# A change to a kernel

A Trainium2 kernel in raw Bass. Each change is traced through the code before it is run; then its result is given, and at the end why.

## The inputs

From the reference program:

~~~python
kernel_name = 'mk_early_fusion_embed_d1_tok_img1024_r4_a88a71'
~~~

The reference program's inputs, by name, type and shape:

~~~text
x: float32 [8, 64, 256, 4]
x_txt: int32 [8, 128]
L0_tok_Wq_w: float32 [64, 64]
L0_tok_Wq_b: float32 [64]
L0_tok_Wk_w: float32 [64, 64]
L0_tok_Wk_b: float32 [64]
L0_tok_Wv_w: float32 [64, 64]
L0_tok_Wv_b: float32 [64]
L0_tok_w_bias: float32 [256, 256]
L0_tok_out_w: float32 [256, 256]
L0_tok_out_b: float32 [256]
L0_tok_ln_g: float32 [256]
L0_tok_ln_b: float32 [256]
L0_tok_local_mask: bool [256, 256]
L0_txt_W_E: float32 [50257, 256]
L0_attn_Wq: float32 [256, 256]
L0_attn_bq: float32 [256]
L0_attn_Wk: float32 [256, 256]
L0_attn_bk: float32 [256]
L0_attn_Wv: float32 [256, 256]
L0_attn_bv: float32 [256]
L0_attn_Wo: float32 [256, 256]
L0_attn_bo: float32 [256]
L0_attn_emb_rel_k: float32 [1, 9, 16]
L0_attn_emb_rel_v: float32 [1, 9, 16]
L0_ffn_Wg: float32 [8, 256, 256]
L0_ffn_Wu: float32 [8, 256, 256]
L0_ffn_Wd: float32 [8, 256, 256]
L0_ffn_Wr: float32 [256, 8]
L0_ffn_temperature: float32 [1]
~~~

## The kernel

This version passes the check below. Parts that the changes do not touch are left out, as marked.

~~~python
from contextlib import ExitStack
import numpy as np
import concourse.bass as bass
from concourse import mybir
F32 = mybir.dt.float32
F32R = mybir.dt.float32r
BF16 = mybir.dt.bfloat16
I32 = mybir.dt.int32
U8 = mybir.dt.uint8
ALU = mybir.AluOpType
ACT = mybir.ActivationFunctionType
AX = mybir.AxisListType.X
P = 128
NB = 8
F, L, H = 64, 256, 4
E = H * F
KT = E // P
TXT = 128
T = L + TXT
TT = T // P
IT = L // P
AH, AD = 16, 16
WIN = 4
NJ = 2 * WIN + 1
NE = 8
FI = 256
FT = FI // P
SLOTS = 6
G8 = P // AD
NEG = 2
Q_PART = [0, 0, 1, 0, 2, 1]
K_PART = [0, 1, 0, 2, 0, 1]
BL = 64
BS = 32
WD_ = BL + 2 * WIN
ROW = WD_ * AH
BT = P
WB = BT + 2 * WIN
ROWB = WB * AH
RJ = NJ * AH
HH = AH // KT
HJ = NJ * HH
BPITCH = BL * ROW + BL * AH
LEAD = 8192
BAND = LEAD + (T // BL) * BPITCH + 8192
PAD = WIN
TP = T + 2 * PAD
GRP = 4
PTS = 6
VC = AD + 1
EPS = 1e-5
ITEMS = AH * TT // 2
WINS = P // BL
N_LOADS = (9, 4, 10 + 3 + NJ)
N_ZERO = 6
LAST_ROWS = 8
N_CONSTS = 11
N_BIAS_ROWS = 3
FILL_MIX = [("residual", 0), ("mix_in", 0), ("turn_x2", 0), ("mix_sums", 0), ("router", 1),
            ("mix_out", 0), ("router_zone", 1), ("mix_norm", 1), ("router_rank", 2),
            ("norm_stats", 2), ("router_pick", 1), ("turn_norm", 2), ("project_qk", 0),
            ("project_rel", 1), ("project_v", 15)]
FILL_MAXIMA = [0, 0, 1] * 8
WEIGHTS_MAXIMA, WEIGHTS_ATTEND = (10, 18), (2, 12)
VALUE_TILES = (2, 0, 1)
FILL_NEGATE = 3
FILL_OUT = [("turn_outputs", 3), ("turn_attn", 6), ("turn_weights", 1), ("rel_values", 1)]
R_DIST = 4
ZONE_LO = float(np.float32(0.5 - np.log(4.0 / 3.0)))
ZONE_HI = 0.5
CENTER = float(np.float32(1.0 / np.e))
class Signal:
    def __init__(self, sem, n, unit=1, first=0):
        self.sem, self.n, self.unit, self.first = sem, n, unit, first
    def at(self, b, k):
        return b * (self.n * self.unit) + k * self.unit + self.first
def fusion_block(nc, a, out):
    ctx = ExitStack()
    def sb(name, shape, dt=F32):
        return ctx.enter_context(nc.sbuf_tensor(name, shape, dt))
    def ps(name, shape, dt=F32):
        return ctx.enter_context(nc.psum_tensor(name, shape, dt))
    def sem(name):
        return ctx.enter_context(nc.semaphore(name))
    def sig(name, n, unit=1, first=0):
        return Signal(sem(name), n, unit, first)
    with ctx:
# ... lines 88 to 90 left out
        earlier = sb("earlier", [P, NE, NE])
# ... lines 92 to 110 left out
        wu_hi = sb("wu_hi", [P, NE, KT, FI], F32R)
        wu_lo = sb("wu_lo", [P, NE, KT, FI], F32R)
# ... lines 113 to 120 left out
        hid = sb("hid", [P, TT, E])
        q_st = sb("q_st", [P, AH, T], BF16)
        k_st = sb("k_st", [P, AH, T], BF16)
        v_one = sb("v_one", [P, TT, AH, VC])
        bands = sb("bands", [P, TT, WD_, AH])
        maxima_sb = sb("maxima", [P, TT, AH])
        neg_max = sb("neg_max", [AH // 2, 2, T], BF16)
        o_sb = sb("o_sb", [P, AH // GRP, T])
        res = sb("res", [P, TT, E])
        x2_hi = sb("x2_hi", [P, KT, T], F32R)
        x2_lo = sb("x2_lo", [P, KT, T], F32R)
        wgt = sb("wgt", [P, TT, NE])
        silu = sb("silu", [P, T])
        hT = sb("hT", [P, 3, T])
        stat = sb("stat", [P, TT, 6])
        mv = sb("mv", [P, TT, 2])
        rstd = sb("rstd", [P, TT])
        eps = sb("eps", [P, 1])
        neg_half = sb("neg_half", [P, 1])
        root_e = sb("root_e", [P, 1])
        one = sb("one", [P, 1])
        spare = sb("spare", [P, 4])
        ZF = 8192
        Z = sb("scratch", [P, ZF])
        def zone(start, *dims, rows=P):
            n = int(np.prod(dims))
            v = Z[0:rows, start:start + n]
            names = "abcd"[:len(dims)]
            if len(dims) > 1:
                v = v.rearrange(f"p ({' '.join(names)}) -> p {' '.join(names)}",
                                **{c: d for c, d in zip(names[1:], dims[1:])})
            return v
# ... lines 153 to 176 left out
        BAND_AT = ZF - TT * ROWB // 2
        band_t = Z[:, BAND_AT:ZF].bitcast(BF16).rearrange("p (i w h) -> p i w h", i=TT, h=AH)
        band_h = Z[:, 0:TT * ROWB // 2].bitcast(BF16).rearrange("p (i h w) -> p i h w", i=TT, h=AH)
        S = ps("S", [P, 8, 512])
        O, G, U = S[:, 3], S[:, 6], S[:, 7]
        D = S[:, 4:6]
        REL_BANKS = (O, S[:, 2])
        d_parts = nc.dram_tensor("d_parts", [6, P, KT, T], BF16, kind="Internal").ap()
        d_zero = nc.dram_tensor("d_zero", [2, AH, T], BF16, kind="Internal").ap()
        d_bias = nc.dram_tensor("d_bias", [2, P, KT], F32, kind="Internal").ap()
        d_emb = nc.dram_tensor("d_emb", [AD, NJ], F32, kind="Internal").ap()
        d_neg = nc.dram_tensor("d_neg", [2, 2, AH // 2, T], BF16, kind="Internal").ap()
        d_band_t = nc.dram_tensor("d_band_t", [T * ROWB], BF16, kind="Internal").ap()
        d_band_s = nc.dram_tensor("d_band_s", [BAND], F32, kind="Internal").ap()
        d_band_w = nc.dram_tensor("d_band_w", [BAND], F32, kind="Internal").ap()
        def dram(t, offset, *dims):
            return bass.AP(tensor=t.tensor, offset=offset, ap=[list(d) for d in dims])
# ... lines 194 to 230 left out
        win_done = sig("win_done", WINS * AH // 2)
# ... lines 232 to 238 left out
        att_dve = sig("att_dve", 2 * TT + 2 * KT)
        at_pe, at_act = sig("at_pe", 2), sig("at_act", 2)
        wo_pe = sig("wo_pe", TT)
        hid_bo = sig("hid_bo", 1)
        res_ready = sig("res_ready", TT)
        ln3 = sig("ln3", 3 * TT)
        x2_pe, x2_hi_done, x2_lo_done = sig("x2_pe", 2), sig("x2_hi_done", 2), sig("x2_lo_done", 2)
        r_pe = sig("r_pe", 1)
        r_act = sig("r_act", 3)
        R_STEPS = 24
        r_dve = sig("r_dve", R_STEPS)
        gate_pe, up_pe = sig("gate_pe", NE * FT), sig("up_pe", NE * FT)
        silu_done = sig("silu_done", NE * FT)
        h_done = sig("h_done", NE * FT)
        down_pe = sig("down_pe", 2 * NE)
        acc_done = sig("acc_done", NE * TT, first=1)
        stored = sig("stored", 1, 16, first=16)
        units = [("gate", 0), ("up", 0), ("gate", 1), ("up", 1)]
        for e in range(NE):
            if e + 1 < NE:
                units += [("gate", 2 * e + 2), ("up", 2 * e + 2)]
            units += [("down", e, 0), ("down", e, 1)]
            if e + 1 < NE:
                units += [("gate", 2 * e + 3), ("up", 2 * e + 3)]
        after = {"up": "hidden", "down": "accumulate"}
        def tiles_of(n):
            h = 2 * (n // 3)
            return (((h, 0), (h, 1)), ((h, 2), (h + 1, 2)), ((h + 1, 0), (h + 1, 1)))[n % 3]
# ... lines 267 to 271 left out
            def flush():
                while late:
                    steps.append(late.pop(0))
            def fill(n):
                for _ in range(min(n, len(left))):
                    unit = left.pop(0)
                    flush()
                    if owed and unit[0] == "down" and unit[2]:
                        steps.append(owed.pop())
                    steps.append(unit)
                    if unit[0] in after:
                        late.append((after[unit[0]],) + unit[1:])
                        seen[unit[0]] += 1
# ... lines 285 to 341 left out
        LATE_STEPS = ("residual", "turn_x2", "router", "router_zone", "router_rank", "router_pick",
                      "gate", "up", "down", "hidden", "accumulate", "store")
        def rounds(engine, parts):
            def do(step, b, f):
                part = parts.get(step[0])
                if part is not None:
                    part(f if step[0] in LATE_STEPS else b, *step[1:])
            for s in schedule(True, False):
                do(s, 0, None)
            with engine.Fori(1, NB - 1) as b:
                for s in schedule(True, True):
                    do(s, b, b - 1)
            for s in schedule(True, True, False):
                do(s, NB - 1, NB - 2)
            for s in schedule(False, True):
                do(s, None, NB - 1)
        def acc_of(parts):
            return TT * (parts // 2) + 2 * (parts % 2)
        def expert_half(n):
            return slice(n % 2 * NE // 2, (n % 2 + 1) * NE // 2)
        def later(b):
            return not isinstance(b, int) or b > 0
# ... lines 364 to 398 left out
            def load(g):
                assert len(groups[g]) == N_LOADS[g]
                with nc.allow_non_contiguous_dma(reason="small bias and embedding columns, once"):
                    for n, (dst, src) in enumerate(groups[g]):
                        if g == 0 and n == N_LOADS[0] - N_BIAS_ROWS:
                            sp.wait_ge(rows_zero, 4)
                        sp.dma_start(dst, src).then_inc(loaded[g], 16)
# ... lines 406 to 411 left out
            def load_x(b):
                sp.dma_start(x_in[0:F, :, :], a["x"][b]).then_inc(x_loaded.sem, 16)
                sp.dma_start(txt_idx[:], a["txt_t"][b]).then_inc(idx_loaded.sem, 16)
            def fetch(b):
                sp.wait_ge(mix_pe.sem, mix_pe.at(b, 7))
                sp.wait_ge(txt_loaded.sem, txt_loaded.at(b, 1))
                load_x(b + 1)
# ... lines 419 to 442 left out
            def load_experts(n, name, done):
                sp.dma_start(w_d[:, expert_half(n)], a[name][expert_half(n)].rearrange(
                    "e (k p) n -> p e k n", p=P)).then_inc(done, 16)
            def more_weights(b, n):
                sp.wait_ge(gu_low, n + 1)
                if n < 2:
                    load_experts(n, "L0_ffn_Wu", gu_loaded[2 + n])
                else:
                    load_experts(n, "L0_ffn_Wd", wd_loaded)
# ... lines 452 to 454 left out
                def part_out(n, done, k, out):
                    sp.wait_ge(done.sem, done.at(b, k))
                    sp.dma_start(d_parts[n], parts[n]
                                 ).then_inc(out.sem, 16)
                def stack(st, base, order):
                    for n in range(SLOTS):
                        sp.dma_start(
                            st[NEG + n:P:G8].rearrange("p h t -> p (h t)"),
                            d_parts[base + order[n]].rearrange("(d g) m t -> d (g m t)", d=AD)
                        ).then_inc(stacked.sem, 16)
# ... lines 465 to 505 left out
            def negate(b, half, seen):
                sp.wait_ge(neg_act.sem, neg_act.at(b, half + 1))
                sp.wait_ge(neg_dve.sem, neg_dve.at(b, half + 1))
                sp.dma_start(d_neg[half].rearrange("i h t -> h i t"), neg_max[:]
                             ).then_inc(neg_out.sem, 16)
                sp.wait_ge(neg_out.sem, neg_out.at(b, half + 1))
                sp.dma_start(q_st[0:NEG, half * AH // 2:(half + 1) * AH // 2], d_neg[half]
                             ).then_inc(neg_in[half].sem, 16)
# ... lines 514 to 529 left out
            def store(f):
                sp.wait_ge(acc_done.sem, acc_done.at(f, NE * TT))
                sp.dma_start(out[f].rearrange("(i p) e -> p i e", p=P), out_st).then_inc(stored.sem, 16)
# ... lines 533 to 537 left out
        def _(pe):
            def turn(dst, src, rows=P):
                return pe.transpose(dst, src, ident[0:rows, 0:rows])
# ... lines 541 to 590 left out
            def turned(src, ready, steps, done, b, bank=0):
                pe.wait_ge(ready.sem, ready.at(b, steps))
                for k in range(KT):
                    for i in range(TT):
                        last = turn(S[:, bank + k, i * P:(i + 1) * P], src[:, i, k * P:(k + 1) * P])
                    last.then_inc(done.sem, 1)
            def turn_norm(b):
                turned(xn, ln2, 3 * TT, xt_pe, b)
            banks = [S[:, 2], S[:, 0], S[:, 1], O]
            def project_qk(b):
                if not later(b):
                    pe.wait_ge(loaded[2], 16 * N_LOADS[2])
                    pe.wait_ge(consts, N_CONSTS)
                pe.wait_ge(xt_act.sem, xt_act.at(b, 2))
                for n, (w, m) in enumerate([(w_q, 0), (w_q, 1), (w_k, 0), (w_k, 1)]):
                    for k in range(KT):
                        mm = pe.matmul(banks[n][:, 0:T], w[:, k, m * P:(m + 1) * P], xn_t[:, k, :],
                                       start=(k == 0), stop=(k == KT - 1))
                    mm.then_inc(proj_pe.sem, 1)
            def project_rel(b):
                for i, copied in enumerate((2, 2, 4)):
                    pe.wait_ge(proj_act.sem, proj_act.at(b, copied))
                    for m in range(KT):
                        mm = pe.matmul(banks[i][:, 0:RJ], qf[:, m, i * P:(i + 1) * P],
                                       rel_k[:, m].rearrange("p j h -> p (j h)"),
                                       start=(m == 0), stop=(m == KT - 1))
                    mm.then_inc(proj_pe.sem, 1)
            def project_v(b):
                for i in range(TT):
                    pe.wait_ge(proj_act.sem, proj_act.at(b, (5, 7, 8)[i]))
                    for k in range(KT):
                        mm = pe.matmul(banks[(3 + i) % 4][:, 0:E], xn_t[:, k, i * P:(i + 1) * P],
                                       w_v[:, k, :], start=(k == 0), stop=(k == KT - 1))
                    mm.then_inc(proj_pe.sem, 1)
# ... lines 625 to 650 left out
            def weights_ready(b):
                pe.wait_ge(wd_loaded, 2 * 16)
                pe.wait_ge(gu_high, 4)
                pe.wait_ge(gu_low, 4)
            def negate(b, half, seen):
                pe.wait_ge(max_done.sem, max_done.at(b, (half + 1) * ITEMS // 2))
                if seen["down"]:
                    pe.wait_ge(acc_done.sem, acc_done.at(b - 1, acc_of(seen["down"])))
                if half:
                    pe.wait_ge(neg_dve.sem, neg_dve.at(b, half))
                for i in range(TT):
                    last = turn(S[0:AH // 2, 5, i * P:(i + 1) * P],
                                maxima_sb[:, i, half * AH // 2:(half + 1) * AH // 2])
                last.then_inc(neg_pe.sem, 1)
            def negated(b, half):
                pe.wait_ge(neg_dve.sem, neg_dve.at(b, half + 1))
# ... lines 667 to 697 left out
            def turn_outputs(b):
                pe.wait_ge(o_copied.sem, o_copied.at(b, AH // GRP))
                for i in range(TT):
                    for g in range(AH // GRP):
                        last = turn(S[:, i, g * P:(g + 1) * P], o_sb[:, g, i * P:(i + 1) * P])
                    last.then_inc(ot_pe.sem, 1)
            def turn_attn(b):
                turned(attn, att_dve, 2 * TT, at_pe, b)
            def turn_weights(b):
                for g in range(KT):
                    pe.wait_ge(att_dve.sem, att_dve.at(b, 2 * TT + g + 1))
                    for i in range(TT):
                        last = turn(REL_BANKS[g][0:HJ, i * P:(i + 1) * P], rel_p[:, i, g])
                    last.then_inc(rw_pe.sem, 1)
            def rel_values(b):
                pe.wait_ge(at_act.sem, at_act.at(b, KT))
                for g in range(KT):
                    pe.wait_ge(rw_act.sem, rw_act.at(b, g + 1))
                    pe.matmul(S[:, g, 0:T], rel_v[:].rearrange("p h d -> p (h d)"), rwt[:, g],
                              start=True, stop=True).then_inc(or_pe.sem, 1)
            def residual(b):
                pe.wait_ge(att_dve.sem, att_dve.at(b, 2 * TT + 2 * KT))
                pe.wait_ge(acc_done.sem, acc_done.at(b - 1, NE * TT))
                for i in range(TT):
                    dst = D[:, i // 2, (i % 2) * E:(i % 2 + 1) * E]
                    for k in range(KT):
                        mm = pe.matmul(dst, attn_t[:, k, i * P:(i + 1) * P], w_o[:, k, :],
                                       start=(k == 0), stop=(k == KT - 1))
                    mm.then_inc(wo_pe.sem, 1)
            def turn_x2(b):
                turned(xn2, ln3, 3 * TT, x2_pe, b, 6)
            def router(b):
                pe.wait_ge(x2_hi_done.sem, x2_hi_done.at(b, 2))
                pe.wait_ge(x2_lo_done.sem, x2_lo_done.at(b, 2))
                pe.wait_ge(res_ready.sem, res_ready.at(b, TT))
                for i in range(TT):
                    n = 0
                    for xs, ws in ((x2_hi, wr_hi), (x2_hi, wr_lo), (x2_lo, wr_hi)):
                        for k in range(KT):
                            mm = pe.matmul(S[:, 5, i * NE:(i + 1) * NE], xs[:, k, i * P:(i + 1) * P],
                                           ws[:, k, :], start=(n == 0), stop=(n == 3 * KT - 1))
                            n += 1
                mm.then_inc(r_pe.sem, 1)
            def hidden_tile(f, n, dst, hi, lo, done, free):
                e, m = n // FT, n % FT
                if n:
                    pe.wait_ge(free.sem, free.at(f, n))
                j = 0
                for ws, xs in ((hi, x2_hi), (hi, x2_lo), (lo, x2_hi)):
                    for k in range(KT):
                        mm = pe.matmul(dst[:, 0:T], ws[:, e, k, m * P:(m + 1) * P], xs[:, k, :],
                                       start=(j == 0), stop=(j == 3 * KT - 1))
                        j += 1
                mm.then_inc(done.sem, 1)
            def gate(f, n):
                hidden_tile(f, n, G, wg_hi, wg_lo, gate_pe, silu_done)
            def up(f, n):
                hidden_tile(f, n, U, wu_hi, wu_lo, up_pe, h_done)
            def down(f, e, part):
                if part == 0:
                    pe.wait_ge(h_done.sem, h_done.at(f, FT * (e + 1)))
                    if e == 0:
                        pe.wait_ge(r_act.sem, r_act.at(f, 1))
                if e:
                    pe.wait_ge(acc_done.sem, acc_done.at(f, acc_of(2 * e - 1 + part)))
                for i in ((0, 1), (2,))[part]:
                    for m in range(FT):
                        mm = pe.matmul(D[:, i // 2, (i % 2) * E:(i % 2 + 1) * E],
                                       hT[:, (FT * e + m) % 3, i * P:(i + 1) * P], w_d[:, e, m, :],
                                       start=(m == 0), stop=(m == FT - 1))
                mm.then_inc(down_pe.sem, 1)
            rounds(pe, {"mix_in": mix_in, "mix_sums": mix_sums, "mix_out": mix_out,
                        "turn_norm": turn_norm, "project_qk": project_qk, "project_rel": project_rel,
# ... lines 771 to 776 left out
        def _(act):
            act.wait_ge(wb_masked, 1)
            nc.scalar.activation(zone(1024, IT, L), zone(0, IT, L), ACT.Exp).then_inc(ew_exp, 1)
            act.wait_ge(ew_turned, IT)
            nc.scalar.activation(ew_t[:], S[:, 0:IT, 0:L], ACT.Copy).then_inc(ew_ready, 1)
            def mix_in(b):
                for i in range(IT):
                    act.wait_ge(mix_pe.sem, mix_pe.at(b, i + 1))
                    nc.scalar.activation(ek[:, i].rearrange("p (h d) -> p h d", h=H),
                                         S[:, i].rearrange("p (h c) -> p h c", h=H)[:, :, 0:F],
                                         ACT.Exp).then_inc(mix_act.sem, 1)
                act.wait_ge(mix_pe.sem, mix_pe.at(b, 3))
                nc.scalar.activation(eq, S[:, 2].rearrange("p (m t) -> p m t", m=KT), ACT.Exp,
                                     scale=-1.0).then_inc(mix_act.sem, 1)
            def prepare(b):
                act.wait_ge(loaded[2], 16 * N_LOADS[2])
                nc.scalar.activation(bq4[:], bq4[:], ACT.Copy, scale=AD ** -0.5).then_inc(consts, 1)
                nc.scalar.activation(wr_hi[:], w_r[:], ACT.Copy).then_inc(wr_high, 1)
            def turn_norm(b):
                if not later(b):
                    act.wait_ge(consts, N_CONSTS)
                for k in range(KT):
                    act.wait_ge(xt_pe.sem, xt_pe.at(b, k + 1))
                    nc.scalar.activation(xn_t[:, k], S[:, k, 0:T], ACT.Copy).then_inc(xt_act.sem, 1)
            banks = [S[:, 2], S[:, 0], S[:, 1], O]
            def project_qk(b):
                for n in range(4):
                    act.wait_ge(proj_pe.sem, proj_pe.at(b, n + 1))
                    dst, bias, scale = (qf, bq4, AD ** -0.5) if n < 2 else (kf, bk1, 1.0)
                    nc.scalar.activation(dst[:, n % 2], banks[n][:, 0:T], ACT.Identity,
                                         bias=bias[:, n % 2:n % 2 + 1], scale=scale
                                         ).then_inc(proj_act.sem, 1)
                    if n % 2:
                        act.wait_ge(proj_act.sem, proj_act.at(b, (2, 5)[n // 2]))
                        nc.scalar.activation(parts[n // 2 * 3], (qf, kf)[n // 2], ACT.Copy
                                             ).then_inc(proj_act.sem, 1)
            def project_rel(b):
                for i in range(TT):
                    act.wait_ge(proj_pe.sem, proj_pe.at(b, 5 + i))
                    nc.scalar.activation(rel_log[:, i], banks[i][:, 0:RJ], ACT.Copy
                                         ).then_inc(proj_act.sem, 1)
                act.wait_ge(proj_act.sem, proj_act.at(b, 9))
                nc.scalar.activation(rel_log_b, rel_log, ACT.Copy).then_inc(proj_act.sem, 1)
            def maxima(b, n):
                if n == 0:
                    act.wait_ge(band_t_in.sem, band_t_in.at(b, 1))
                pair = n // 3 + 1
                if n % 3 == 0 and pair < AH // 2:
                    heads = slice(2 * pair, 2 * pair + 2)
                    nc.scalar.activation(band_h[:, :, heads], band_t[:, :, :, heads].rearrange("p i w h -> p i h w"),
                                         ACT.Copy).then_inc(band_turned.sem, 1)
            def negate(b, half, seen):
                act.wait_ge(neg_pe.sem, neg_pe.at(b, half + 1))
                if half:
                    act.wait_ge(neg_out.sem, neg_out.at(b, 1))
                elif later(b):
                    act.wait_ge(neg_out.sem, neg_out.at(b - 1, 2))
                nc.scalar.activation(neg_max[:, 0], S[0:AH // 2, 5, 0:T], ACT.Copy, scale=-1.0
                                     ).then_inc(neg_act.sem, 1)
            def attend(b, n, seen):
                act.wait_ge(sc_add.sem, sc_add.at(b, WINS * (n + 1)))
                (h, i), (h2, _) = tiles_of(n)
                if h >= PTS and n % 3 == 0:
                    act.wait_ge(pv_done.sem, pv_done.at(b, (h - PTS) // GRP + 1))
                    act.wait_ge(win_done.sem, win_done.at(b, WINS * ((h - PTS) // 2 + 1)))
                s0 = h % PTS
                dst = p_t[:, s0:s0 + 2, i, :] if h2 > h else p_t[:, s0, 0:2, :]
                c0 = 2 * (n % 3)
                nc.scalar.activation(dst, S[:, c0:c0 + 2, PAD:PAD + T], ACT.Exp).then_inc(exp_done.sem, 1)
            def copy(b, g):
                act.wait_ge(pv_done.sem, pv_done.at(b, g + 1))
                nc.scalar.activation(o_sb[:, g], S[:, 6 + g % 2, 0:T], ACT.Copy).then_inc(o_copied.sem, 1)
            def turn_weights(b):
                for g in range(KT):
                    act.wait_ge(rw_pe.sem, rw_pe.at(b, g + 1))
                    nc.scalar.activation(rwt[:, g], REL_BANKS[g][0:HJ, 0:T], ACT.Copy).then_inc(rw_act.sem, 1)
            def turn_attn(b):
                for k in range(KT):
                    act.wait_ge(at_pe.sem, at_pe.at(b, k + 1))
                    nc.scalar.activation(attn_t[:, k], S[:, k, 0:T], ACT.Copy).then_inc(at_act.sem, 1)
            def turn_x2(b):
                for k in range(KT):
                    act.wait_ge(x2_pe.sem, x2_pe.at(b, k + 1))
                    nc.scalar.activation(x2_hi[:, k], S[:, 6 + k, 0:T], ACT.Copy).then_inc(x2_hi_done.sem, 1)
            def router(b):
                act.wait_ge(r_pe.sem, r_pe.at(b, 1))
                act.wait_ge(stored.sem, stored.at(b - 1, 1))
                nc.scalar.activation(rt[0], S[:, 5, 0:TT * NE].rearrange("p (i e) -> p i e", i=TT),
                                     ACT.Exp, scale=neg_temp[:]).then_inc(r_act.sem, 1)
                act.wait_ge(r_dve.sem, r_dve.at(b, R_DIST))
                nc.scalar.activation(rt[4], rt[3], ACT.Exp, scale=-1.0 / 0.1).then_inc(r_act.sem, 1)
                nc.scalar.activation(rt[5], rt[3], ACT.Exp, scale=-1.0 / 0.3).then_inc(r_act.sem, 1)
            def gate(f, n):
                act.wait_ge(gate_pe.sem, gate_pe.at(f, n + 1))
                if n:
                    act.wait_ge(h_done.sem, h_done.at(f, n))
                nc.scalar.activation(silu[:], G[:, 0:T], ACT.Silu).then_inc(silu_done.sem, 1)
            rounds(act, {"mix_in": mix_in, "prepare": prepare, "turn_norm": turn_norm,
                         "project_qk": project_qk, "project_rel": project_rel, "maxima": maxima,
                         "negate": negate, "attend": attend, "copy": copy, "turn_weights": turn_weights,
                         "turn_attn": turn_attn, "turn_x2": turn_x2, "router": router, "gate": gate})
        @block.vector
        def _(dve):
            for part in (wkv, wq_t, resid, x_in):
                dve.memset(part[F:P], 0.0).then_inc(rows_zero, 1)
            dve.wait_ge(rows_zero, 4)
            dve.memset(x_in[F:F + 1], 1.0).then_inc(ones_ready, 1)
            dve.memset(bands[:], 0.0).then_inc(zero_ready, 1)
            dve.memset(spare[:, 2:3], 0.0).then_inc(stored.sem, 16)
            dve.memset(spare[:, 3:4], 0.0).then_inc(acc_done.sem, 1)
            dve.wait_ge(loaded[0], 16 * N_LOADS[0])
            dve.tensor_copy(zone(1024, IT, L), Z[:, 512:640].bitcast(U8).rearrange("p (i s) -> p i s", i=IT)
                            ).then_inc(mask_float, 1)
# ... lines 890 to 896 left out
            def stats(b, sg, k, src, tiles):
                for i in range(tiles):
                    dve.bn_stats(stat[:, i], src(i)).then_inc(sg.sem, 1)
                dve.wait_ge(sg.sem, sg.at(b, k + tiles))
                dve.memset(spare[:, 0:1], 0.0)
                for i in range(tiles):
                    dve.bn_aggr(mv[:, i], stat[:, i]).then_inc(sg.sem, 1)
            def norm(b, sg, rooted, src, dst, tiles):
                dve.wait_ge(rooted.sem, rooted.at(b, 2))
                for i in range(tiles):
                    dve.tensor_scalar(dst(i), src(i), mv[:, i, 0:1], rstd[:, i:i + 1], ALU.subtract,
                                      ALU.mult).then_inc(sg.sem, 1)
            def mix_in(b):
                for i in range(IT):
                    dve.wait_ge(mix_act.sem, mix_act.at(b, i + 1))
                    dve.tensor_tensor(ekv[:, i].rearrange("p (h d) -> p h d", h=H),
                                      ek[:, i].rearrange("p (h d) -> p h d", h=H),
                                      S[:, i].rearrange("p (h c) -> p h c", h=H)[:, :, F:2 * F],
                                      ALU.mult).then_inc(mix_dve.sem, 1)
            def mix_sums(b):
                dve.wait_ge(mix_act.sem, mix_act.at(b, 3))
                dve.wait_ge(mix_pe.sem, mix_pe.at(b, 4))
                dve.scalar_tensor_tensor(dd.rearrange("p m t -> p (m t)"), eq.rearrange("p m t -> p (m t)"),
                                         1.0, O[:, 0:KT * L], ALU.add, ALU.mult).then_inc(mix_dve.sem, 1)
                dve.wait_ge(mix_dve.sem, mix_dve.at(b, 3))
                dve.reciprocal(dd, dd).then_inc(mix_dve.sem, 1)
                dve.wait_ge(mix_pe.sem, mix_pe.at(b, 5))
                dve.wait_ge(mix_dve.sem, mix_dve.at(b, 4))
                dve.tensor_tensor(y_t.rearrange("p m t -> p (m t)"), S[:, 0, 0:KT * L],
                                  dd.rearrange("p m t -> p (m t)"), ALU.mult).then_inc(mix_dve.sem, 1)
            def mixed(i):
                return S[:, 1, i * E:(i + 1) * E]
            def mix_out(b):
                dve.wait_ge(mix_pe.sem, mix_pe.at(b, 7))
                stats(b, mix_dve, 5, mixed, IT)
            def mix_norm(b):
                norm(b, mix_dve, mix_root, mixed, lambda i: hid[:, i], IT)
# ... lines 934 to 962 left out
            def norm_stats(b):
                dve.wait_ge(hid_ready.sem, hid_ready.at(b, 5))
                stats(b, ln2, 0, lambda i: hid[:, i], TT)
            def turn_norm(b):
                norm(b, ln2, ln2_root, lambda i: hid[:, i], lambda i: xn[:, i], TT)
            banks = [O, S[:, 2], S[:, 0]]
            def project_qk(b):
                for n, (src, p3) in enumerate(((qf, parts[0:3]), (kf, parts[3:6]))):
                    k = 3 * n
                    dve.wait_ge(proj_act.sem, proj_act.at(b, (3, 6)[n]))
                    if n:
                        dve.wait_ge(split.sem, split.at(b, k))
                    dve.tensor_tensor(rest, src, p3[0], ALU.subtract).then_inc(split.sem, 1)
                    dve.wait_ge(split.sem, split.at(b, k + 1))
                    dve.tensor_copy(p3[1], rest).then_inc(split.sem, 1)
                    dve.wait_ge(split.sem, split.at(b, k + 2))
                    dve.tensor_tensor(p3[2], rest, p3[1], ALU.subtract).then_inc(split.sem, 1)
            def project_v(b):
                for i in range(TT):
                    dve.wait_ge(proj_pe.sem, proj_pe.at(b, 8 + i))
                    dve.tensor_tensor(v_one[:, i, :, 0:AD],
                                      banks[i][:, 0:E].rearrange("p (h d) -> p h d", h=AH),
                                      bv_all[:].rearrange("p (h d) -> p h d", h=AH), ALU.add
                                      ).then_inc(v_done.sem, 1)
            def maxima(b, n):
                if n == 0:
                    dve.wait_ge(band_t_in.sem, band_t_in.at(b, 1))
                    dve.tensor_copy(band_h[:, :, 0:2], band_t[:, :, :, 0:2].rearrange("p i w h -> p i h w")
                                    ).then_inc(band_first.sem, 1)
                dve.wait_ge(max_pe.sem, max_pe.at(b, n + 1))
                (h, i), (h2, _) = tiles_of(n)
                dst = maxima_sb[:, i, h:h + 2] if h2 > h else maxima_sb[:, 0:2, h]
                c0 = 2 * (n % 2)
                dve.tensor_reduce(dst, S[:, c0:c0 + 2, PAD:PAD + T], AX, ALU.max).then_inc(max_done.sem, 1)
            def negate(b, half, seen):
                dve.wait_ge(neg_act.sem, neg_act.at(b, half + 1))
                dve.scalar_tensor_tensor(neg_max[:, 1], S[0:AH // 2, 5, 0:T], -1.0, neg_max[:, 0],
                                         ALU.mult, ALU.subtract).then_inc(neg_dve.sem, 1)
# ... lines 1001 to 1013 left out
            def turn_outputs(b):
                dve.wait_ge(win_done.sem, win_done.at(b, WINS * 6))
                for i in range(TT):
                    dve.wait_ge(ot_pe.sem, ot_pe.at(b, i + 1))
                    heads = S[:, i].rearrange("p (h d) -> p h d", h=AH)
                    dve.reciprocal(rden[:, i], heads[:, :, AD]).then_inc(att_dve.sem, 1)
                    dve.wait_ge(att_dve.sem, att_dve.at(b, 2 * i + 1))
                    dve.tensor_tensor(attn[:, i].rearrange("p (h d) -> p h d", h=AH), heads[:, :, 0:AD],
                                      rden[:, i].unsqueeze(2).broadcast_to([P, AH, AD]), ALU.mult
                                      ).then_inc(att_dve.sem, 1)
            def turn_weights(b):
                dve.wait_ge(relw_in.sem, relw_in.at(b, TT))
                by_j = rel_w.rearrange("p i (j h) -> p i j h", j=NJ)
                for g in range(KT):
                    heads = slice(g * HH, (g + 1) * HH)
                    dve.tensor_tensor(rel_p[:, :, g].rearrange("p i (j h) -> p i j h", j=NJ), by_j[:, :, :, heads],
                                      rden[:, :, heads].unsqueeze(2).broadcast_to([P, TT, NJ, HH]), ALU.mult
                                      ).then_inc(att_dve.sem, 1)
            def rel_values(b):
                for k in range(KT):
                    dve.wait_ge(at_act.sem, at_act.at(b, k + 1))
                    dve.wait_ge(or_pe.sem, or_pe.at(b, k + 1))
                    dve.tensor_tensor(attn_t[:, k], S[:, k, 0:T], attn_t[:, k], ALU.add).then_inc(att_dve.sem, 1)
            def residual(b):
                dve.wait_ge(hid_bo.sem, hid_bo.at(b, 1))
                for i in range(TT):
                    dve.wait_ge(wo_pe.sem, wo_pe.at(b, max(i + 1, 2)))
                    src = D[:, i // 2, (i % 2) * E:(i % 2 + 1) * E]
                    dve.tensor_tensor(res[:, i], src, hid[:, i], ALU.add).then_inc(res_ready.sem, 1)
                dve.wait_ge(res_ready.sem, res_ready.at(b, TT))
                stats(b, ln3, 0, lambda i: res[:, i], TT)
            def turn_x2(b):
                norm(b, ln3, ln3_root, lambda i: res[:, i], lambda i: xn2[:, i], TT)
                for k in range(KT):
                    dve.wait_ge(x2_hi_done.sem, x2_hi_done.at(b, k + 1))
                    dve.tensor_tensor(x2_lo[:, k], S[:, 6 + k, 0:T], x2_hi[:, k].bitcast(F32), ALU.subtract
                                      ).then_inc(x2_lo_done.sem, 1)
            def stepper(b, k):
                def step(ins):
                    k[0] += 1
                    ins.then_inc(r_dve.sem, 1)
                    dve.wait_ge(r_dve.sem, r_dve.at(b, k[0]))
                return step
            ex, inh, zone_, dist, w, fb, rank, fbw = rt[0:8]
            def router(b):
                k = [0]
                step = stepper(b, k)
                dve.wait_ge(r_act.sem, r_act.at(b, 1))
                step(dve.tensor_scalar(inh, ex, 1.0, None, ALU.add))
                step(dve.reciprocal(inh, inh))
                step(dve.tensor_scalar(dist, inh, CENTER, None, ALU.subtract))
                step(dve.scalar_tensor_tensor(dist, dist, -1.0, dist, ALU.mult, ALU.max))
                assert k[0] == R_DIST
                step(dve.tensor_scalar(zone_, inh, ZONE_HI, None, ALU.is_le))
                step(dve.scalar_tensor_tensor(zone_, inh, ZONE_LO, zone_, ALU.is_ge, ALU.mult))
            def each(x):
                return x.unsqueeze(2).broadcast_to([P, TT, NE])
            def router_zone(b):
                step = stepper(b, [R_DIST + 2])
                dve.wait_ge(r_act.sem, r_act.at(b, 3))
                step(dve.tensor_tensor(w, w, zone_, ALU.mult))
                step(dve.tensor_reduce(rsum, w, AX, ALU.add))
                step(dve.tensor_scalar(rsum, rsum, 1e-8, None, ALU.is_lt))
            def router_rank(b):
                step = stepper(b, [R_DIST + 5])
                other = fb.unsqueeze(2).broadcast_to([P, TT, NE, NE])
                own = fb.unsqueeze(3).broadcast_to([P, TT, NE, NE])
                low = earlier[:].unsqueeze(1).broadcast_to([P, TT, NE, NE])
                step(dve.tensor_tensor(rpair, other, own, ALU.is_equal))
                step(dve.tensor_tensor(rpair, rpair, low, ALU.mult))
                step(dve.tensor_tensor(rpair2, other, own, ALU.is_gt))
                step(dve.tensor_tensor(rpair, rpair, rpair2, ALU.add))
                step(dve.tensor_reduce(rank, rpair, AX, ALU.add))
# ... lines 1087 to 1089 left out
                step(dve.scalar_tensor_tensor(fbw, rank, 2.0, fb, ALU.is_lt, ALU.mult))
                step(dve.tensor_reduce(rt[8][:, :, 0], fbw, AX, ALU.add))
                step(dve.tensor_scalar(rt[8][:, :, 0], rt[8][:, :, 0], 1e-8, None, ALU.max))
                step(dve.reciprocal(rt[8][:, :, 0], rt[8][:, :, 0]))
                step(dve.tensor_tensor(fbw, fbw, each(rt[8][:, :, 0]), ALU.mult))
                dve.memset(spare[:, 0:1], 0.0)
                step(dve.copy_predicated(w, each(rsum.bitcast(I32)), fbw))
                step(dve.tensor_reduce(rt[8][:, :, 1], w, AX, ALU.add))
                step(dve.tensor_scalar(rt[8][:, :, 1], rt[8][:, :, 1], 1e-8, None, ALU.max))
                step(dve.reciprocal(rt[8][:, :, 1], rt[8][:, :, 1]))
                step(dve.tensor_tensor(wgt[:], w, each(rt[8][:, :, 1]), ALU.mult))
                assert k[0] == R_STEPS
            def hidden(f, n):
                dve.wait_ge(silu_done.sem, silu_done.at(f, n + 1))
                dve.wait_ge(up_pe.sem, up_pe.at(f, n + 1))
                if n >= 3:
                    dve.wait_ge(down_pe.sem, down_pe.at(f, 2 * ((n - 3) // FT + 1)))
                dve.tensor_tensor(hT[:, n % 3], silu[:], U[:, 0:T], ALU.mult).then_inc(h_done.sem, 1)
            def accumulate(f, e, part):
                dve.wait_ge(down_pe.sem, down_pe.at(f, 2 * e + part + 1))
                if e and part == 0:
                    dve.wait_ge(acc_done.sem, acc_done.at(f, TT * e))
                last = e == NE - 1
                if last and part == 0 and not (isinstance(f, int) and f == NB - 1):
                    dve.wait_ge(win_done.sem, win_done.at(f + 1, WINS * 6))
                    dve.wait_ge(pv_done.sem, pv_done.at(f + 1, AH // GRP))
                for i in ((0, 1), (2,))[part]:
                    dve.scalar_tensor_tensor((out_st if last else res)[:, i], D[:, i // 2, (i % 2) * E:(i % 2 + 1) * E],
                                             wgt[:, i, e:e + 1], res[:, i], ALU.mult, ALU.add
                                             ).then_inc(acc_done.sem, 1)
            rounds(dve, {"mix_in": mix_in, "mix_sums": mix_sums, "mix_out": mix_out, "mix_norm": mix_norm,
                         "prepare": prepare, "norm_stats": norm_stats, "turn_norm": turn_norm,
                         "project_qk": project_qk, "project_v": project_v, "maxima": maxima,
                         "negate": negate, "attend": attend, "turn_outputs": turn_outputs,
                         "turn_weights": turn_weights, "rel_values": rel_values, "residual": residual,
                         "turn_x2": turn_x2, "router": router, "router_zone": router_zone,
                         "router_rank": router_rank, "router_pick": router_pick,
                         "hidden": hidden, "accumulate": accumulate})
        @block.gpsimd
        def _(pool):
            for n, (dst, value) in enumerate(((one, 1.0), (eps, EPS), (neg_half, -0.5),
                                              (root_e, float(E) ** 0.5))):
                nc.gpsimd.memset(dst[:], value).then_inc(pool_consts, 1)
            nc.gpsimd.memset(v_one[:], 1.0).then_inc(pool_consts, 1)
            pool.wait_ge(pool_consts, 5)
            nc.gpsimd.memset(k_st[:], 0.0).then_inc(pool_consts, 1)
            nc.gpsimd.memset(q_st[:], 0.0).then_inc(pool_consts, 1)
            pool.wait_ge(pool_consts, 7)
            nc.gpsimd.memset(k_st[0:NEG], 1.0).then_inc(pool_consts, 1)
            pool.wait_ge(pool_consts, 8)
            def root(b, stats, steps, done, tiles):
                pool.wait_ge(stats.sem, stats.at(b, steps))
                nc.gpsimd.tensor_tensor(rstd[:, 0:tiles], mv[:, 0:tiles, 1], eps[:].broadcast_to([P, tiles]),
                                        ALU.add).then_inc(done.sem, 1)
                pool.wait_ge(done.sem, done.at(b, 1))
                nc.gpsimd.tensor_tensor(rstd[:, 0:tiles], rstd[:, 0:tiles],
                                        neg_half[:].broadcast_to([P, tiles]), ALU.pow
                                        ).then_inc(done.sem, 1)
            def mix_in(b):
                pool.wait_ge(idx_loaded.sem, idx_loaded.at(b, 1))
                if later(b):
                    pool.wait_ge(hid_ready.sem, hid_ready.at(b - 1, 5))
                nc.gpsimd.tensor_tensor(spare[:, 1:2], one[:], one[:], ALU.mult)
                pool.indirect_dma_start(txt_row[:], None, a["L0_txt_W_E"],
                                        bass.IndirectOffsetOnAxis(ap=txt_idx[:, 0:1], axis=0)
                                        ).then_inc(txt_loaded.sem, 16)
            def mix_sums(b):
                pool.wait_ge(txt_loaded.sem, txt_loaded.at(b, 1))
                if later(b):
                    pool.wait_ge(res_ready.sem, res_ready.at(b - 1, TT))
                nc.gpsimd.tensor_tensor(hid[:, IT], txt_row[:], root_e[:].broadcast_to([P, E]), ALU.mult
                                        ).then_inc(hid_ready.sem, 1)
            def mix_out(b):
                root(b, mix_dve, 5 + 2 * IT, mix_root, IT)
            def mix_norm(b):
                if not later(b):
                    pool.wait_ge(loaded[1], 16 * N_LOADS[1])
                for i in range(IT):
                    pool.wait_ge(mix_dve.sem, mix_dve.at(b, 5 + 2 * IT + 1 + i))
                    nc.gpsimd.tensor_tensor(hid[:, i], hid[:, i], ln_g[:], ALU.mult).then_inc(hid_ready.sem, 1)
                    pool.wait_ge(hid_ready.sem, hid_ready.at(b, 2 + 2 * i))
                    nc.gpsimd.tensor_tensor(hid[:, i], hid[:, i], ln_b[:], ALU.add).then_inc(hid_ready.sem, 1)
            def norm_stats(b):
                root(b, ln2, 2 * TT, ln2_root, TT)
            def project_rel(b):
                if not later(b):
                    pool.wait_ge(loaded[2], 16 * N_LOADS[2])
                pool.wait_ge(ln2.sem, ln2.at(b, 3 * TT))
                nc.gpsimd.tensor_tensor(hid[:], hid[:], bo_all[:].unsqueeze(1).broadcast_to([P, TT, E]),
                                        ALU.add).then_inc(hid_bo.sem, 1)
            def weights(b):
                for n in range(4):
                    hi, lo = ((wg_hi, wg_lo), (wu_hi, wu_lo))[n // 2]
                    half = expert_half(n)
                    pool.wait_ge(gu_loaded[n], 16)
                    nc.gpsimd.tensor_tensor(hi[:, half], w_d[:, half], one[:].unsqueeze(2).unsqueeze(3).broadcast_to(
                        [P, NE // 2, KT, FI]), ALU.mult).then_inc(gu_high, 1)
                    pool.wait_ge(gu_high, n + 1)
                    nc.gpsimd.tensor_tensor(lo[:, half], w_d[:, half],
                                            hi[:, half].bitcast(F32), ALU.subtract).then_inc(gu_low, 1)
                pool.wait_ge(gu_low, 4)
            def attend(b, n, seen):
                if n % 3 < 2:
                    return
                pair = n // 3
                pool.wait_ge(exp_done.sem, exp_done.at(b, n + 1))
                if n == 2 and not later(b):
                    for m, at in enumerate((0, PAD + T)):
                        pads = bass.AP(tensor=Z, offset=at, ap=[[ZF, P], [TP, PTS * TT], [1, PAD]])
                        nc.gpsimd.memset(pads, 0.0).then_inc(pool_consts, 1)
                    pool.wait_ge(pool_consts, 10)
                for c in range(P // BL):
                    rows = slice(c * BL, (c + 1) * BL)
                    if c or pair:
                        pool.wait_ge(win_done.sem, win_done.at(b, WINS * pair + c))
                    else:
                        pool.wait_ge(hid_bo.sem, hid_bo.at(b, 1))
                    slot = 2 * pair % PTS
                    win = bass.AP(tensor=Z, offset=Z[rows].offset + slot * TT * TP + PAD + c * BL - WIN,
                                  ap=[[Z[rows].ap[0][0], BL], [TT * TP, 2], [TP + P, TT], [1, WD_]])
                    nc.gpsimd.tensor_tensor(
                        bands[rows, :, :, 2 * pair:2 * pair + 2].rearrange("p i w h -> p h i w"), win,
                        one[rows].unsqueeze(2).unsqueeze(3).broadcast_to([BL, 2, TT, WD_]), ALU.mult
                    ).then_inc(win_done.sem, 1)
            def residual(b):
                root(b, ln3, 2 * TT, ln3_root, TT)
            rounds(pool, {"mix_in": mix_in, "mix_sums": mix_sums, "mix_out": mix_out,
                          "mix_norm": mix_norm, "norm_stats": norm_stats, "project_rel": project_rel,
                          "weights": weights, "attend": attend, "residual": residual})
_NAMES = ["x", "L0_tok_w_bias", "L0_tok_Wk_b", "L0_tok_Wv_b", "L0_tok_Wq_b", "L0_tok_out_w", "L0_tok_out_b",
          "L0_tok_ln_g", "L0_tok_ln_b", "L0_txt_W_E", "L0_attn_Wq", "L0_attn_bq", "L0_attn_Wk", "L0_attn_bk",
          "L0_attn_Wv", "L0_attn_bv", "L0_attn_Wo", "L0_attn_bo", "L0_attn_emb_rel_k", "L0_attn_emb_rel_v",
          "L0_ffn_Wg", "L0_ffn_Wu", "L0_ffn_Wd", "L0_ffn_Wr", "L0_ffn_temperature"]
def kernel(**inputs):
    import concourse.bacc as bacc
    from concourse.bass_utils import run_bass_kernel_spmd
    data = {n: np.ascontiguousarray(inputs[n]) for n in _NAMES}
    data["tok_wk_t"] = np.ascontiguousarray(np.asarray(inputs["L0_tok_Wk_w"]).T)
    data["tok_wv_t"] = np.ascontiguousarray(np.asarray(inputs["L0_tok_Wv_w"]).T)
    data["tok_wq_t"] = np.ascontiguousarray(np.asarray(inputs["L0_tok_Wq_w"]).T)
    data["txt_t"] = np.ascontiguousarray(inputs["x_txt"]).reshape(NB, TXT, 1)
# ... lines 1231 to 1233 left out
    data["head_of_row"] = (row[:, None, None] // AD + (P // AD) * np.arange(KT)[None, :, None]
                           == np.arange(AH)[None, None, :]).astype(np.float32)
# ... lines 1236 to 1240 left out
    for name, array in data.items():
        arrays[f"in_{name}"] = array
        aps[name] = nc.dram_tensor(f"in_{name}", array.shape, mybir.dt.from_np(array.dtype),
                                   kind="ExternalInput").ap()
    out = nc.dram_tensor("out_0", (NB, T, E), F32, kind="ExternalOutput").ap()
# ... lines 1246 to 1248 left out
~~~

## The check

Each version is built for the chip and then run in the instruction-level simulator with its race detector on. The run must end, and the outputs must be finite and agree with the reference within bounds. A version can fail by a data race, a semaphore race, a deadlock, NaN or inf, wrong values, a read of memory that it has not written, or a refusal by the build. The simulator fills memory that was never written with NaN and refuses most reads of bytes that still belong to an earlier tile.

## Change 1, to the kernel above

~~~diff
--- before.py
+++ after.py
@@ -59,8 +59,8 @@
 FILL_MIX = [("residual", 0), ("mix_in", 0), ("turn_x2", 0), ("mix_sums", 0), ("router", 1),
             ("mix_out", 0), ("router_zone", 1), ("mix_norm", 1), ("router_rank", 2),
             ("norm_stats", 2), ("router_pick", 1), ("turn_norm", 2), ("project_qk", 0),
-            ("project_rel", 1), ("project_v", 15)]
-FILL_MAXIMA = [0, 0, 1] * 8
+            ("project_rel", 1), ("project_v", 13)]
+FILL_MAXIMA = [0, 1, 0, 0, 1, 1] * 3 + [0, 1, 0, 0, 0, 0]
 WEIGHTS_MAXIMA, WEIGHTS_ATTEND = (10, 18), (2, 12)
 VALUE_TILES = (2, 0, 1)
 FILL_NEGATE = 3
@@ -130,7 +130,7 @@
         x2_hi = sb("x2_hi", [P, KT, T], F32R)
         x2_lo = sb("x2_lo", [P, KT, T], F32R)
         wgt = sb("wgt", [P, TT, NE])
-        silu = sb("silu", [P, T])
+        silu, up_sb = sb("silu", [P, T]), sb("up_sb", [P, T])
         hT = sb("hT", [P, 3, T])
         stat = sb("stat", [P, TT, 6])
         mv = sb("mv", [P, TT, 2])
@@ -248,7 +248,7 @@
         R_STEPS = 24
         r_dve = sig("r_dve", R_STEPS)
         gate_pe, up_pe = sig("gate_pe", NE * FT), sig("up_pe", NE * FT)
-        silu_done = sig("silu_done", NE * FT)
+        silu_done, up_copied = sig("silu_done", NE * FT), sig("up_copied", NE * FT)
         h_done = sig("h_done", NE * FT)
         down_pe = sig("down_pe", 2 * NE)
         acc_done = sig("acc_done", NE * TT, first=1)
@@ -752,7 +752,7 @@
             def gate(f, n):
                 hidden_tile(f, n, G, wg_hi, wg_lo, gate_pe, silu_done)
             def up(f, n):
-                hidden_tile(f, n, U, wu_hi, wu_lo, up_pe, h_done)
+                hidden_tile(f, n, U, wu_hi, wu_lo, up_pe, up_copied)
             def down(f, e, part):
                 if part == 0:
                     pe.wait_ge(h_done.sem, h_done.at(f, FT * (e + 1)))
@@ -871,10 +871,15 @@
                 if n:
                     act.wait_ge(h_done.sem, h_done.at(f, n))
                 nc.scalar.activation(silu[:], G[:, 0:T], ACT.Silu).then_inc(silu_done.sem, 1)
+            def hidden(f, n):
+                act.wait_ge(up_pe.sem, up_pe.at(f, n + 1))
+                if n:
+                    act.wait_ge(h_done.sem, h_done.at(f, n))
+                nc.scalar.activation(up_sb[:], U[:, 0:T], ACT.Copy).then_inc(up_copied.sem, 1)
             rounds(act, {"mix_in": mix_in, "prepare": prepare, "turn_norm": turn_norm,
                          "project_qk": project_qk, "project_rel": project_rel, "maxima": maxima,
                          "negate": negate, "attend": attend, "copy": copy, "turn_weights": turn_weights,
-                         "turn_attn": turn_attn, "turn_x2": turn_x2, "router": router, "gate": gate})
+                         "turn_attn": turn_attn, "turn_x2": turn_x2, "router": router, "gate": gate, "hidden": hidden})
         @block.vector
         def _(dve):
             for part in (wkv, wq_t, resid, x_in):
@@ -1099,12 +1104,6 @@
                 step(dve.reciprocal(rt[8][:, :, 1], rt[8][:, :, 1]))
                 step(dve.tensor_tensor(wgt[:], w, each(rt[8][:, :, 1]), ALU.mult))
                 assert k[0] == R_STEPS
-            def hidden(f, n):
-                dve.wait_ge(silu_done.sem, silu_done.at(f, n + 1))
-                dve.wait_ge(up_pe.sem, up_pe.at(f, n + 1))
-                if n >= 3:
-                    dve.wait_ge(down_pe.sem, down_pe.at(f, 2 * ((n - 3) // FT + 1)))
-                dve.tensor_tensor(hT[:, n % 3], silu[:], U[:, 0:T], ALU.mult).then_inc(h_done.sem, 1)
             def accumulate(f, e, part):
                 dve.wait_ge(down_pe.sem, down_pe.at(f, 2 * e + part + 1))
                 if e and part == 0:
@@ -1124,7 +1123,7 @@
                          "turn_weights": turn_weights, "rel_values": rel_values, "residual": residual,
                          "turn_x2": turn_x2, "router": router, "router_zone": router_zone,
                          "router_rank": router_rank, "router_pick": router_pick,
-                         "hidden": hidden, "accumulate": accumulate})
+                         "accumulate": accumulate})
         @block.gpsimd
         def _(pool):
             for n, (dst, value) in enumerate(((one, 1.0), (eps, EPS), (neg_half, -0.5),
@@ -1213,9 +1212,18 @@
                     ).then_inc(win_done.sem, 1)
             def residual(b):
                 root(b, ln3, 2 * TT, ln3_root, TT)
+            def turn_outputs(b):
+                pool.wait_ge(win_done.sem, win_done.at(b, WINS * AH // 2))
+            def hidden(f, n):
+                pool.wait_ge(silu_done.sem, silu_done.at(f, n + 1))
+                pool.wait_ge(up_copied.sem, up_copied.at(f, n + 1))
+                if n >= 3:
+                    pool.wait_ge(down_pe.sem, down_pe.at(f, 2 * ((n - 3) // FT + 1)))
+                nc.gpsimd.tensor_tensor(hT[:, n % 3], silu[:], up_sb[:], ALU.mult).then_inc(h_done.sem, 1)
             rounds(pool, {"mix_in": mix_in, "mix_sums": mix_sums, "mix_out": mix_out,
                           "mix_norm": mix_norm, "norm_stats": norm_stats, "project_rel": project_rel,
-                          "weights": weights, "attend": attend, "residual": residual})
+                          "weights": weights, "attend": attend, "turn_outputs": turn_outputs, "residual": residual,
+                          "hidden": hidden})
 _NAMES = ["x", "L0_tok_w_bias", "L0_tok_Wk_b", "L0_tok_Wv_b", "L0_tok_Wq_b", "L0_tok_out_w", "L0_tok_out_b",
           "L0_tok_ln_g", "L0_tok_ln_b", "L0_txt_W_E", "L0_attn_Wq", "L0_attn_bq", "L0_attn_Wk", "L0_attn_bk",
           "L0_attn_Wv", "L0_attn_bv", "L0_attn_Wo", "L0_attn_bo", "L0_attn_emb_rel_k", "L0_attn_emb_rel_v",
~~~

### Trace

1. The hunks, in order.
- `project_v` fill goes from 15 to 13, and `FILL_MAXIMA` becomes a 24-entry list with sum 3·3+1 = 10. This moves the expert units within the schedule.
- New SBUF tensor `up_sb` [128, 384] fp32.
- New semaphore `up_copied`, 16 counts per round.
- PE `up` now frees bank U (`S[:, 7]`) on `up_copied` instead of `h_done`.
- New ACT `hidden` copies U into `up_sb` and increments `up_copied`.
- DVE `hidden` is removed, with its waits on `silu_done`, `up_pe` and `down_pe`.
- New Pool `turn_outputs` (a wait on `win_done`) and Pool `hidden` (`hT = silu * up_sb`, increments `h_done`).

2. Unit count. There are 16 gate + 16 up + 16 down = 48 units. The old fills give mix 24, maxima 8, negate 3 and out 11, which is 46 if `FILL_NEGATE` is used once. The new fills give 22 + 10 + 3 + 11 = 46. The total is unchanged, and the length 24 equals `ITEMS`. How the last units are placed lies in `schedule`, which is left out. Mix fills before `project_v` sum to 9. Unit 22 is the last placed before maxima: the order is g0 u0 g1 u1, then g2 u2 d00 d01 g3 u3 (10), g4 u4 d10 d11 g5 u5 (16), g6 u6 d20 d21 g7 u7 (22). Units 23 and 24 (g8, u8) now fall among the maxima steps. The printed maxima code reads banks `c0 = 2 * (n % 2)`, so 0 to 3, while the units use banks 4 to 7. No shared bank appears there.

3. Legality and space. The Pool product has both inputs and its output in SBUF, all fp32. The Trainium skill ("PSUM — Partial Sum Buffer") says GpSimd cannot touch PSUM, and the ACT copy is what keeps U away from it. ScalarE may read PSUM. `up_sb` adds 384·4 = 1536 bytes per partition. The total cannot be formed because allocations are left out.

4. Bank U within a round. ACT `hidden(n)` waits for `up_pe` ≥ 16f+n+1, then reads U. PE `up(n)` for n>0 waits for `up_copied` ≥ 16f+n. With f=0, up(1) waits for 1, up(8) for 8 and up(15) for 15, each being the copy of the preceding tile. U has a single reader now, so this closes on `pe.wait_ge(free.sem, free.at(f, n))`.

5. Bank U across rounds. up(0) has no wait. Is the read by copy(15) of round f ordered before the next write of bank 7? Copy(15) leads to Pool `hidden(15)` (waits `up_copied` 16f+16), then `h_done` 16f+16, then PE `down(7, 0)` waiting on `h_done.at(f, 16)`. Every later PE write follows that wait, including `turn_x2` into banks 6 and 7. The `values` writes to `S[:, 6 + g % 2]` during attention are left out. If they fall after down(7,0) the same chain covers them. If they fell earlier, the old cover would also have been `h_done`, whose meaning ("U was read") still holds through the Pool wait on `up_copied`.

6. `up_sb` and `silu`. The first write of `up_sb` is ACT copy(0), and the Pool read waits for `up_copied` ≥ 1, so nothing unwritten is read. For n>0 the overwrite waits on `h_done.at(f, n)`, the Pool read of tile n−1. For n=0, f>0 there is no direct wait. However, ACT waits for `up_pe` 16f+1, and PE issued that up(0) after passing `h_done.at(f-1, 16)` in down(7,0). The same chain through `gate_pe` covers `silu`. On ACT, the neighbours Silu(n) and copy(n) write different tensors and read banks 6 and 7.

7. Do ACT and PE collide on a bank? Copy(n) reads bank 7 while PE may run gate(n+1) into bank 6, guarded by `silu_done.at(f, n+1)`, or a down into banks 4 and 5. These banks differ from 7. DVE no longer reads bank 7 in `hidden`. Its `turn_x2` read of banks 6 and 7 precedes PE `router` via `x2_lo_done`.

8. The `hT` slots. The write of slot n%3 waits on `down_pe.at(f, 2*((n-3)//2+1))`. For n=3 the value is 2 (both downs of expert 0, which read slots 0 and 1). For n=4 it is 2, for n=5 it is 4, and for n=15 it is 14. The wait moved unchanged. For n<3 in a later round, `silu_done` follows gate(n), which follows the preceding round's downs on PE. The Trainium skill ("PSUM — Partial Sum Buffer") states that matmuls complete in program order, so the increment on gate's last matmul covers them. Pool writes to one slot three tiles apart are ordered through `h_done` → down → `down_pe`.

9. Deadlock. `fill` flushes `late` before appending the next unit, so hidden(n) is placed after up(n) and before gate(n+1). ACT runs gate(n), hidden(n), gate(n+1). The last of these waits for Pool hidden(n), which needs only the two earlier ACT instructions and downs placed earlier: hidden(3) follows u3 at position 10, after d01 at 8. Within the hidden step the order is PE → ACT → Pool, with no back edge. Could Pool be held by an earlier step that waits on a later one? `root` waits on DVE stats of its own step, and `mix_norm` on `mix_dve` of its step. `attend` waits on `exp_done` of its step, and `weights` runs where no experts are scheduled alongside, unless its position differs in the omitted lines. The new `turn_outputs` wait asks for `win_done` ≥ 16b+16, which Pool's own 8 pairs × 2 windows supply, all issued earlier.

10. Semaphores. `up_copied` has the single producer ACT with 16 increments per round. `h_done` moves wholly to Pool, still with 16. Can two Pool increments of `h_done` be in flight together? Hidden(n+1) waits for `up_copied` n+2, which itself waited for `h_done` n+1, so they are serial.

11. What went away with DVE `hidden`? DVE loses its waits on `silu_done`, `up_pe` and `down_pe`. `accumulate` keeps its own waits on `down_pe` and `acc_done`. The old DVE `hidden` also sat between other DVE instructions. `wgt` is finished by `step`, which waits on `r_dve`. The `h_done` increments no longer carry DVE history to PE. Does PE need it? The down into D waits on `acc_done`. For e=0 it waits on `r_act` 1, and the DVE `residual` reads of D are covered by `res_ready.at(b, TT)` in PE `router`. `x2_lo` is covered by `x2_lo_done`. For down(0,1) into bank 5 the `r_act` wait of part 0 stands earlier on PE. The DVE `negate` read of bank 5 has `negated` on PE. DVE `attend` adds into S are left out.

12. Pool neighbours. `hidden` touches `hT`, `silu` and `up_sb`, which no other Pool instruction uses. Each Q7 core stays on its own partitions. The values are unchanged: an fp32 copy followed by an fp32 product.

13. Weighing. No certain fault follows from the printed lines. The riskiest new access is the unguarded n=0 overwrite of `up_sb` by ACT, closed by `pe.wait_ge(h_done.sem, h_done.at(f, FT * (e + 1)))` in down(7,0) and then `up_pe`. The possible faults are, in order, a race from the shifted fills or lost DVE ordering in omitted code, then an SBUF overflow from 1536 bytes. The forecast is that the version passes.

Verdict before the run: it passes the check (chance of passing: 71 in 100).

### Result

The version passed the check. It also gave the right result on a Trainium2 chip.

## Why change 1 passed

A near version failed with a data race:

~~~text
RaceCondition: Serialization hazard (Pool instruction with Q7 core 0 reading SBUF partitions 64-79 then Pool instruction with Q7 core 4 reading SBUF partitions 64-79): the earlier instruction is Pool instruction #94 and engine Pool is only synchronized with Pool instructions through #93 when the current instruction issues; two Q7 cores both reading, or both writing, the same 16 SBUF partitions at the same time can corrupt data and hang the Pool engine (seen on trn2 hardware). Make the Pool engine wait for the earlier instruction's completion before it issues the current one.
Earlier instruction:
[cut]
~~~

From that version to this one:

~~~diff
--- before.py
+++ after.py
@@ -1213,4 +1213,6 @@
             def residual(b):
                 root(b, ln3, 2 * TT, ln3_root, TT)
+            def turn_outputs(b):
+                pool.wait_ge(win_done.sem, win_done.at(b, WINS * AH // 2))
             def hidden(f, n):
                 pool.wait_ge(silu_done.sem, silu_done.at(f, n + 1))
@@ -1221,5 +1223,6 @@
             rounds(pool, {"mix_in": mix_in, "mix_sums": mix_sums, "mix_out": mix_out,
                           "mix_norm": mix_norm, "norm_stats": norm_stats, "project_rel": project_rel,
-                          "weights": weights, "attend": attend, "residual": residual, "hidden": hidden})
+                          "weights": weights, "attend": attend, "turn_outputs": turn_outputs, "residual": residual,
+                          "hidden": hidden})
 _NAMES = ["x", "L0_tok_w_bias", "L0_tok_Wk_b", "L0_tok_Wv_b", "L0_tok_Wq_b", "L0_tok_out_w", "L0_tok_out_b",
           "L0_tok_ln_g", "L0_tok_ln_b", "L0_txt_W_E", "L0_attn_Wq", "L0_attn_bq", "L0_attn_Wk", "L0_attn_bk",
~~~

The weakest place is Pool `hidden` running next to Pool `attend`. The window product in `attend` works on `rows = slice(c * BL, (c + 1) * BL)`, which is partitions 64-127 for c = 1. `hidden` covers all 128 partitions.

The deciding rule comes from the message: two Q7 cores both reading, or both writing, the same 16 partitions at once can corrupt data and hang Pool, so the later instruction must wait for the earlier one to complete. The pair is cut from the message. It is likely the last window (core 0 on 64-79) and the first `hidden` of the `FILL_OUT` fills (core 4 on 64-79).

The waits in `hidden` on `silu_done`, `up_copied` and `down_pe` do not reach that window. The added `pool.wait_ge(win_done.sem, win_done.at(b, WINS * AH // 2))` asks for 16b+16, which is all 8 × 2 windows.

The original kernel has the same windows. There Pool's next work was likely `root` in `residual`, which waits on `ln3` and likely follows the last window through `relw_in` (its producer is left out). The near version on a chip: not run.

The trace in hindsight. The pass was forecast without the real risk. Step 13 named the `up_sb` overwrite, and step 9 tested the `turn_outputs` wait only for deadlock. Steps 4-6, 8 and 10 closed the new handoffs correctly.

False steps:
- Step 12, "Each Q7 core stays on its own partitions": the message shows cores 0 and 4 both reading 64-79.
- Step 2, "sum to 9": the sum is 11. Mix is 26 old and 24 new, so both totals are 48, not "46".
- Step 2, "Unit 22 is the last placed before maxima": it is unit 24 (u8). Units 25 and 26 (d30, d31) move.

Steps 2, 5, 9 and 11 leaned on left-out lines. The result settles the space and fill doubts.

To carry over. When work moves onto GpSimd, list the Pool instruction issued just before each new one. If that neighbour covers a partition range starting above 0, check for a wait on its completion semaphore even where the two share no tensor.
